# Test-time memory update, retrieval and routed expert MLP with layer norms

A Trainium2 kernel in raw Bass, and a series of changes to it. Each change is traced through the code, then its result is given.

The kernel handles 2048 tokens as four blocks of 512: it normalises them, trains a two-layer memory with one Adam-style step, retrieves through the updated weights, and passes the result through routed experts. In the training phase PE and ACT walk the lists that `wave(w)` yields, where `LAG` staggers the stages so that several blocks are in flight. PE writes products into eight PSUM banks of 512 float32 columns, ACT applies sigmoids and copies, DVE does the elementwise work and statistics, and Pool computes the reciprocal square roots. Banks and the two-slot rings `nsig1` and `nsig2` are reused from block to block. Explicit semaphores order the engines, most of them counting one increment per block, so a wait for b + 1 stands for block b being done.

## The inputs

The reference program's inputs, by name, type and shape:

~~~text
L0_attn_x: float32 [8, 256, 128]
L0_attn_Wk: float32 [128, 128]
L0_attn_bk: float32 [128]
L0_attn_Wq: float32 [128, 128]
L0_attn_bq: float32 [128]
L0_attn_Wv: float32 [128, 128]
L0_attn_bv: float32 [128]
L0_attn_Wlr: float32 [128, 1]
L0_attn_blr: float32 [1]
L0_attn_W1: float32 [128, 128]
L0_attn_b1: float32 [128]
L0_attn_W2: float32 [128, 128]
L0_attn_b2: float32 [128]
L0_ffn_ln_g: float32 [128]
L0_ffn_ln_b: float32 [128]
L0_ffn_rW: float32 [128, 8]
L0_ffn_rb: float32 [8]
L0_ffn_W1: float32 [8, 128, 256]
L0_ffn_b1: float32 [8, 256]
L0_ffn_W2: float32 [8, 256, 128]
L0_ffn_b2: float32 [8, 128]
~~~

## The kernel

This version passes the check below. Parts that the changes do not touch are left out, as marked.

~~~python
from contextlib import ExitStack
import concourse.bass as bass
from concourse import mybir
ALU = mybir.AluOpType
ACT = mybir.ActivationFunctionType
AX_X = mybir.AxisListType.X
F32 = mybir.dt.float32
F32R = mybir.dt.float32r
P = 128
BLOCK = 512
LN_EPS = 1e-5
LR = 0.01
WD = 0.01
MAX_ALR = 0.1
ADAM_EPS = 1e-8
def widths(D, E, HF):
    packs = []
    for names in ((("Wk", D), ("Wv", D), ("W1", D), ("Wlr", D), ("blr", 1), ("vectors", 7 + E * HF // D)),
                  (("W2", D), ("W2T", D), ("Wq", D), ("rW", E), ("rb", E), ("b2", D))):
        pack, first = {}, 0
        for name, width in names:
            pack[name] = (first, width)
            first += width
        packs.append((pack, first))
    return packs
def memory_and_experts(nc, x, early, late, fW1, fW2, out):
    B, S, D = x.shape
    E, H, HF = fW1.shape
    N = B * S
    T = N // P
    NB = N // BLOCK
    TB = BLOCK // P
    C = HF // P
    assert D == P and H == P and T == NB * TB
    UB = E * C
    STEPS = NB * E
    PIECES = 4
    GRAD_SCALE = 2.0 * MAX_ALR / D
    x_v = x.rearrange("b s d -> (b s) d").rearrange("(p t) d -> p t d", p=P)
    out_v = out.rearrange("b s d -> (b s) d").rearrange("(p t) d -> p t d", p=P)
    with ExitStack() as ctx:
        def sb(name, shape, dt=F32):
            return ctx.enter_context(nc.sbuf_tensor(name, shape, dt))
        def sem(name):
            return ctx.enter_context(nc.semaphore(name))
        bank = [ctx.enter_context(nc.psum_tensor(f"bank{i}", [P, BLOCK], F32)) for i in range(8)]
# ... lines 47 to 51 left out
        vT = sb("vT", [P, N])
        sig1 = sb("sig1", [P, N])
        s1 = sb("s1", [P, N])
        h1T = sb("h1T", [P, N])
        sig2 = sb("sig2", [P, N])
        s2 = sb("s2", [P, N])
        alrT = sb("alrT", [P, N])
# ... lines 59 to 64 left out
        dpT = alrT
        dz2T, dz1T = sig2, sig1
        NSIG_RING = 2
        nsig1 = sb("nsig1", [P, NSIG_RING * BLOCK])
        nsig2 = sb("nsig2", [P, NSIG_RING * BLOCK])
        r_sig1, r_h1T, r_sig2, rT = s1, xnT, s2, vT
        zT = alrT
# ... lines 72 to 78 left out
        wT = sb("wT", [TB * E, NB * P])
        b2_diag = sb("b2_diag", [TB * E, BLOCK])
        def buffers(*tensors):
            return [tensor[:, i * BLOCK:(i + 1) * BLOCK] for tensor in tensors for i in range(NB)]
        g_buf = buffers(sig1, h1T, k_tok[:].rearrange("p t d -> p (t d)"))
        G_RING = len(g_buf)
        y_tok = xnT[:].rearrange("p (t d) -> p t d", d=D)
        ident = sb("ident", [P, P])
        (early_at, early_width), (late_at, late_width) = widths(D, E, HF)
        early_sb = sb("early_sb", [P, early_width])
        late_sb = sb("late_sb", [P, late_width])
        def part(pack, at, name):
            first, width = at[name]
            return pack[:, first:first + width]
        wk_sb, wv_sb, w1_sb, wlr_b, blr_b, cols = (part(early_sb, early_at, n) for n in early_at)
        w2_sb, w2T_sb, wq_sb, rw_sb, rb_b, _ = (part(late_sb, late_at, n) for n in late_at)
        BK, BQ, BV, B1, B2, G, BB, FB1 = range(8)
        w1n, w2n = sb("w1n", [P, P]), sb("w2n", [P, P])
        adam_tmp = sb("adam_tmp", [P, 2, P])
        gb = sb("gb", [P, 2, NB])
        gbs = sb("gbs", [P, 2])
        gb_tmp = sb("gb_tmp", [P, 2])
        bn = sb("bn", [P, 2])
        stats = sb("stats", [P, T, 6])
        LX, LR_, L1, LZ, LY = range(5)
        mv = sb("mv", [P, 5, T, 2])
        vpe = sb("vpe", [P, 5, T])
        rstd = sb("rstd", [P, 5, T])
        shift = sb("shift", [P, 2, T])
        minus_half = sb("minus_half", [P, TB])
        ramp = sb("ramp", [P, TB, E])
        lg, ex, pr, eq, oh1, oh2 = (kT[:, i * T * E:(i + 1) * T * E].rearrange("p (t e) -> p t e", e=E)
                                    for i in range(6))
        w_tok = sb("w_tok", [P, T, E])
        red = kT[:, 6 * T * E:7 * T * E].rearrange("p (i t) -> p i t", t=T)
        x_in = [sem(f"x_in{i}") for i in range(NB)]
        early_in, late_in, fw1_in, fw2_in = (sem(n) for n in ("early_in", "late_in", "fw1_in", "fw2_in"))
        out_done = sem("out_done")
        zeroed, ident_ready, half_ready, table_ready, ramp_ready = (sem(n) for n in (
            "zeroed", "ident_ready", "half_ready", "table_ready", "ramp_ready"))
        b2_zeroed, b2_in, fw_hi_done, fw_lo_done = (sem(n) for n in (
            "b2_zeroed", "b2_in", "fw_hi_done", "fw_lo_done"))
        dve_step = sem("dve_step")
        vpe_ready = [sem(f"vpe_ready{i}") for i in range(5)]
        rstd_ready = [sem(f"rstd_ready{i}") for i in range(5)]
        xn_ready, k_mm, kT_ready, v_mm, z1_mm, sig1_ready, nsig1_ready = (sem(n) for n in (
            "xn_ready", "k_mm", "kT_ready", "v_mm", "z1_mm", "sig1_ready", "nsig1_ready"))
        s1_done, h1_done, hv_done, alr_mm, alr_ready, z2_mm, sig2_ready, nsig2_ready, s2_done = (sem(n) for n in (
            "s1_done", "h1_done", "hv_done", "alr_mm", "alr_ready", "z2_mm", "sig2_ready", "nsig2_ready", "s2_done"))
        e_done, m2_done, dz2_done, dh1_mm, dh1_done, m1_done, dz1_done = (
            sem(n) for n in ("e_done", "m2_done", "dz2_done", "dh1_mm", "dh1_done", "m1_done", "dz1_done"))
        tr_mm, tr_out, q_mm, qT_ready, gw2_mm, gw1_mm, w2n_ready, w1n_ready, bn_ready = (
            sem(n) for n in ("tr_mm", "tr_out", "q_mm", "qT_ready", "gw2_mm", "gw1_mm",
                             "w2n_ready", "w1n_ready", "bn_ready"))
        rz1_mm, rsig1_ready, rh1_done, rz2_mm, rsig2_ready, r_done, r_tr = (sem(n) for n in (
            "rz1_mm", "rsig1_ready", "rh1_done", "rz2_mm", "rsig2_ready", "r_done", "r_tr"))
        x1_ready, zt_ready, zt_tr, zT_ready, zhi_done, zlo_done = (
            sem(n) for n in ("x1_ready", "zt_ready", "zt_tr",
                             "zT_ready", "zhi_done", "zlo_done"))
        lg_mm, lg_shift, ex_ready, w_ready, w_tr, wT_ready = (sem(n) for n in (
            "lg_mm", "lg_shift", "ex_ready", "w_ready", "w_tr", "wT_ready"))
        rs1_done, rs2_done, shift_ready, lg_read, dp_done = (sem(n) for n in (
            "rs1_done", "rs2_done", "shift_ready", "lg_read", "dp_done"))
        h_mm, g_done, y_mm, b2_mm, init_done, acc_done, yn_done = (sem(n) for n in (
            "h_mm", "g_done", "y_mm", "b2_mm", "init_done", "acc_done", "yn_done"))
        WAVE = ["dh1", "dz2", "z2", "h1", "z1", "dz1", "gw2", "k", "gw1", "v", "alr", "x", "kp", "fw"]
        LAG = {"dh1": -1, "dz2": -1, "z2": 0, "h1": 0, "z1": 1, "dz1": -1, "gw2": -1, "k": 0, "gw1": -1,
               "v": 1, "alr": 1, "x": 3, "kp": 2, "fw": 0}
        def wave(w):
            if w == NB:
                last = NB - 1
                yield from (("dh1", last), ("dz2", last), ("q", 0), ("gw2", last), ("dz1", last), ("q", 1),
                            ("gw1", last), ("q", 2), ("q", 3))
                return
            for what in WAVE:
                b = w + LAG[what]
                if 0 <= b < NB:
                    yield what, b
        TURNS = [("x", 0), ("x", 1), ("x", 2)]
        for w in range(NB + 1):
            TURNS += [step for step in wave(w) if step[0] in ("x", "k", "h1", "dz2", "dz1")]
        PARTS = [(TB * b, TB) for b in range(NB - 1)] + [(T - TB, TB // 2), (T - TB // 2, TB // 2)]
        def part_tiles(q):
            return slice(PARTS[q][0], sum(PARTS[q]))
        def turn(kind, b):
            return TURNS.index((kind, b))
        WARM_UP = 28
        H_BANK, Y_BANK, B2_BANK = (0, 1, 5), (6, 2), 3
        AHEAD = 2
        NORM_R, RESIDUAL, NORM_Z, Y_STATS, Y_NORM, Z_LOW, LOGITS_SHIFT, ROUTE = -2, -1, 0, 1, 2, 2, 4, (5, 6)
        R_TR, Z_TR, LOGITS, EXP, W_TR, B2_TERM = -2, 2, 3, 5, 7, 8
        def due(position, slot):
            b, rest = divmod(slot - position, E)
            return b + 1 if rest == 0 and 0 <= b < NB - 1 else None
        RZ1, RZ2 = (0, 1, 2, 0), (3, 5, 6, 2)
        def tiles(b):
            return range(TB * b, TB * b + TB)
        def cut(tensor, b):
            return tensor[:, b * BLOCK:(b + 1) * BLOCK]
        def tok(tensor, b):
            return tensor[:, TB * b:TB * b + TB, :]
        def col(i):
            return cols[:, i:i + 1]
        def bank3(i):
            return bank[i][:].rearrange("p (t d) -> p t d", d=P)
        block = ctx.enter_context(nc.Block())
        @block.sync
        def _(sp):
            def load_x(b):
                sp.dma_start(tok(x_tok, b), tok(x_v, b)).then_inc(x_in[b], 16)
            load_x(0)
            sp.dma_start(early_sb[:], early).then_inc(early_in, 16)
            load_x(1)
            load_x(2)
# ... lines 193 to 208 left out
        def _(pool):
            pool.memset(ident[:], 0.0).then_inc(zeroed, 1)
            pool.wait_ge(zeroed, 1)
            pool.affine_select(out=ident[:], in_=ident[:], compare_op=ALU.not_equal, fill=1.0, base=0,
                               pattern=[[-1, P]], channel_multiplier=1).then_inc(ident_ready, 1)
            pool.memset(minus_half[:], -0.5).then_inc(half_ready, 1)
            pool.wait_ge(half_ready, 1)
            def rsqrt(ln, b, where=None):
                where = where or slice(TB * b, TB * b + TB)
                pool.wait_ge(vpe_ready[ln], b + 1)
                pool.tensor_tensor(rstd[:, ln, where], vpe[:, ln, where],
                                   minus_half[:, 0:where.stop - where.start],
                                   ALU.pow).then_inc(rstd_ready[ln], 1)
            rsqrt(LX, 0)
            rsqrt(LX, 1)
            rsqrt(LX, 2)
            rsqrt(LX, 3)
            pool.iota(ramp[:], pattern=[[0, TB], [-1, E]], base=E, channel_multiplier=0,
                      allow_small_or_imprecise_dtypes=True).then_inc(ramp_ready, 1)
            pool.memset(b2_diag[:], 0.0).then_inc(b2_zeroed, 1)
            rsqrt(LR_, 0)
            rsqrt(LZ, 0)
            rsqrt(L1, 0)
            for slot in range(-AHEAD, STEPS):
                b = due(NORM_R, slot)
                if b:
                    rsqrt(LR_, b)
                b = due(RESIDUAL, slot)
                if b:
                    rsqrt(LZ, b)
                    rsqrt(L1, b)
# ... lines 240 to 245 left out
        def _(pe):
            def mm(out_, lhsT, rhs, start=True, stop=True):
                return pe.matmul(out_, lhsT, rhs, start=start, stop=stop)
            def transposed(kind, b, pieces):
                n = turn(kind, b)
                if n:
                    pe.wait_ge(tr_out, n)
                for i in range(TB):
                    last = pe.transpose(bank[7][:, i * P:(i + 1) * P], pieces(i), ident[:])
                last.then_inc(tr_mm, 1)
            def feature_major_x(b):
                pe.wait_ge(xn_ready, b + 1)
                transposed("x", b, lambda i: xn_tok[:, TB * b + i, :])
            def token_major(kind, source, b, ready):
                pe.wait_ge(ready, b + 1)
                transposed(kind, b, lambda i: source[:, b * BLOCK + i * P:b * BLOCK + (i + 1) * P])
            def k_product(b):
                pe.wait_ge(tr_out, turn("x", b) + 1)
                if b:
                    pe.wait_ge(kT_ready, b)
                if b >= 2:
                    pe.wait_ge(alr_ready, b)
                mm(bank[1][:], wk_sb, cut(xnT, b)).then_inc(k_mm, 1)
            def q_product(b):
                pe.wait_ge(late_in, 16)
                if b:
                    pe.wait_ge(qT_ready, b)
                else:
                    pe.wait_ge(alr_ready, NB)
                mm(bank[1][:], wq_sb, cut(xnT, b)).then_inc(q_mm, 1)
            def v_product(b):
                if b:
                    pe.wait_ge(hv_done, b)
                mm(bank[2][:], wv_sb, cut(xnT, b)).then_inc(v_mm, 1)
            def alr_product(b):
                pe.wait_ge(kT_ready, max(b + 1, 2))
                if b:
                    pe.wait_ge(alr_ready, b)
                mm(bank[1][:], wlr_b, cut(xnT, b)).then_inc(alr_mm, 1)
            def z1_product(b):
                pe.wait_ge(kT_ready, b + 1)
                if b:
                    pe.wait_ge(sig1_ready, b)
                    pe.wait_ge(s1_done, b)
                mm(bank[3][:], w1_sb, cut(kT, b)).then_inc(z1_mm, 1)
            def z2_product(b):
                pe.wait_ge(h1_done, b + 1)
                if b == 0:
                    pe.wait_ge(late_in, 16)
                else:
                    pe.wait_ge(sig2_ready, b)
                    pe.wait_ge(s2_done, b)
                mm(bank[5][:], w2_sb, cut(h1T, b)).then_inc(z2_mm, 1)
            def dh1_product(b):
                pe.wait_ge(dz2_done, b + 1)
                if b:
                    pe.wait_ge(dh1_done, b)
                mm(bank[6][:], w2T_sb, cut(dz2T, b)).then_inc(dh1_mm, 1)
            def gradient(into, left, right, b, kind, done):
                pe.wait_ge(tr_out, turn(kind, b) + 1)
                for t in tiles(b):
                    last = mm(into, left[:, t, :], right[:, t, :], start=(t == 0), stop=(t == T - 1))
                if b == NB - 1:
                    last.then_inc(done, 1)
            def keep_clock(scratch, count):
                for _ in range(count):
                    pe.transpose(bank[scratch][:, 0:P], ident[:], ident[:])
            pe.wait_ge(ident_ready, 1)
            keep_clock(6, WARM_UP)
            feature_major_x(0)
            pe.wait_ge(early_in, 16)
            k_product(0)
            feature_major_x(1)
# ... lines 319 to 323 left out
            steps = {
                "dh1": dh1_product, "z2": z2_product, "v": v_product, "z1": z1_product,
                "alr": alr_product, "kp": k_product, "q": q_product, "x": feature_major_x,
                "k": lambda b: token_major("k", kT, b, kT_ready),
                "h1": lambda b: token_major("h1", h1T, b, h1_done),
                "dz2": lambda b: token_major("dz2", dz2T, b, dz2_done),
                "dz1": lambda b: token_major("dz1", dz1T, b, dz1_done),
                "gw2": lambda b: gradient(bank[0][:, 0:P], h1_tok, dz2_tok, b, "dz2", gw2_mm),
                "gw1": lambda b: gradient(bank[4][:, 0:P], k_tok, dz1_tok, b, "dz1", gw1_mm),
            }
            for w in range(NB + 1):
                for what, b in wave(w):
                    if what in steps:
                        steps[what](b)
            def rz1_product(b):
                if b == 0:
                    pe.wait_ge(w1n_ready, 1)
                pe.wait_ge(qT_ready, 1 if b == 0 else NB)
                if b == 2:
                    pe.wait_ge(hv_done, NB)
                if b == NB - 1:
                    pe.wait_ge(rs1_done, 1)
                mm(bank[RZ1[b]][:], w1n[:], cut(qT, b)).then_inc(rz1_mm, 1)
            def rz2_product(b):
                pe.wait_ge(rh1_done, b + 1)
                if b == 0:
                    pe.wait_ge(w2n_ready, 1)
                    pe.wait_ge(dh1_done, NB)
                if b == NB - 1:
                    pe.wait_ge(rs1_done, 3)
                mm(bank[RZ2[b]][:], w2n[:], cut(r_h1T, b)).then_inc(rz2_mm, 1)
            def r_transpose(b):
                pe.wait_ge(r_done, b + 1)
                if b:
                    pe.wait_ge(lg_read, b)
                for i in range(TB):
                    last = pe.transpose(bank[4][:, i * P:(i + 1) * P],
                                        rT[:, b * BLOCK + i * P:b * BLOCK + (i + 1) * P], ident[:])
                last.then_inc(r_tr, 1)
            def z_transpose(b):
                pe.wait_ge(zt_ready, b + 1)
                if b:
                    pe.wait_ge(zhi_done, b)
                    pe.wait_ge(wT_ready, b)
                else:
                    pe.wait_ge(dh1_done, NB)
                for i, t in enumerate(tiles(b)):
                    last = pe.transpose(bank[7][:, i * P:(i + 1) * P], zt_tok[:, t, :], ident[:])
                last.then_inc(zt_tr, 1)
            def logits(b):
                pe.wait_ge(zT_ready, b + 1)
                pe.wait_ge(x1_ready, b + 1)
                for i, t in enumerate(tiles(b)):
                    last = mm(bank[4][:, i * E:(i + 1) * E], zT[:, t * P:(t + 1) * P], rw_sb)
                last.then_inc(lg_mm, 1)
            def w_transpose(b):
                pe.wait_ge(w_ready, b + 1)
                pe.wait_ge(zhi_done, b + 1)
                pe.transpose(bank[7][0:TB * E, 0:P], w_tok[:, TB * b:TB * b + TB, :].rearrange("p t e -> p (t e)"),
                             ident[:]).then_inc(w_tr, 1)
            def b2_term(b):
                if b == 0:
                    pe.wait_ge(b2_in, 16 * TB)
                    pe.wait_ge(rs2_done, 1)
                else:
                    pe.wait_ge(init_done, b)
                pe.wait_ge(wT_ready, b + 1)
                mm(bank[B2_BANK][:], wT[:, b * P:(b + 1) * P], b2_diag[:]).then_inc(b2_mm, 1)
# ... lines 392 to 405 left out
            logits(0)
            def product3(into, w_hi, w_lo, a_hi, a_lo, start, stop):
                mm(into, w_hi, a_hi, start=start, stop=False)
                mm(into, w_lo, a_hi, start=False, stop=False)
                return mm(into, w_hi, a_lo, start=False, stop=stop)
            def hidden(n):
                j, i = divmod(n, UB)
                s = slice(i * P, (i + 1) * P)
                if i == 0:
                    pe.wait_ge(zhi_done, j + 1)
                    pe.wait_ge(zlo_done, j + 1)
                if n >= len(H_BANK):
                    pe.wait_ge(g_done, n - len(H_BANK) + 1)
                product3(bank[H_BANK[n % len(H_BANK)]][:], fW1_hi[:, s], fW1_lo[:, s], cut(z_hi, j), cut(z_lo, j),
                         True, True).then_inc(h_mm, 1)
            def output(m):
                e = m % E
                into = bank[Y_BANK[m % len(Y_BANK)]]
                pe.wait_ge(g_done, C * m + C)
                if m >= len(Y_BANK):
                    pe.wait_ge(acc_done, m - len(Y_BANK) + 1)
                for i in range(TB):
                    for c in range(C):
                        last = mm(into[:, i * P:(i + 1) * P], g_buf[(C * m + c) % G_RING][:, i * P:(i + 1) * P],
                                  fW2_sb[:, (e * C + c) * H:(e * C + c + 1) * H], start=(c == 0), stop=(c == C - 1))
                last.then_inc(y_mm, 1)
# ... lines 432 to 448 left out
                if due(R_TR, slot):
                    r_transpose(due(R_TR, slot))
                if due(Z_TR, slot):
                    z_transpose(due(Z_TR, slot))
                if due(LOGITS, slot):
                    logits(due(LOGITS, slot))
                if due(W_TR, slot):
                    w_transpose(due(W_TR, slot))
        @block.scalar
        def _(act):
            def copy(dst, src, s, **kw):
                act.activation(dst, src, ACT.Identity, **kw).then_inc(s, 1)
            def sigmoid(b, product, source, into, bias, s):
                act.wait_ge(product, b + 1)
                act.activation(cut(into, b), source[:], ACT.Sigmoid, bias=bias).then_inc(s, 1)
            def one_less(b, sig, into, ready, read, s):
                slot = b % NSIG_RING
                act.wait_ge(ready, b + 1)
                if b >= NSIG_RING:
                    act.wait_ge(read, b - NSIG_RING + 1)
                act.activation(into[:, slot * BLOCK:(slot + 1) * BLOCK], cut(sig, b), ACT.Identity,
                               scale=-1.0, bias=1.0).then_inc(s, 1)
            def transposed(kind, b, into):
                n = turn(kind, b)
                act.wait_ge(tr_mm, n + 1)
                act.activation(into, bank3(7), ACT.Identity).then_inc(tr_out, 1)
            def xnT_out(b):
                transposed("x", b, cut(xnT, b).rearrange("p (t d) -> p t d", d=P))
            def kT_out(b):
                act.wait_ge(k_mm, b + 1)
                copy(cut(kT, b), bank[1][:], kT_ready, bias=col(BK))
            def sig1_out(b):
                sigmoid(b, z1_mm, bank[3], sig1, col(B1), sig1_ready)
                one_less(b, sig1, nsig1, sig1_ready, dz1_done, nsig1_ready)
            def sig2_out(b):
                sigmoid(b, z2_mm, bank[5], sig2, col(B2), sig2_ready)
                one_less(b, sig2, nsig2, sig2_ready, dz2_done, nsig2_ready)
            def fw1_high(piece):
                if piece == 0:
                    act.wait_ge(fw1_in, 16)
                s = slice(piece * E * HF // PIECES, (piece + 1) * E * HF // PIECES)
                copy(fW1_hi[:, s], fW_raw[:, s], fw_hi_done)
            def qT_out(b):
                act.wait_ge(q_mm, b + 1)
                copy(cut(qT, b), bank[1][:], qT_ready, bias=col(BQ))
            def alr_out(b):
                sigmoid(b, alr_mm, bank[1], alrT, blr_b, alr_ready)
            act.wait_ge(half_ready, 1)
            act.activation(gb_tmp[:, 0:1], minus_half[:, 0:1], ACT.Sigmoid).then_inc(table_ready, 1)
            xnT_out(0)
            act.wait_ge(early_in, 16)
            kT_out(0)
            xnT_out(1)
# ... lines 502 to 505 left out
            steps = {
# ... lines 507 to 509 left out
                "h1": lambda b: transposed("h1", b, tok(h1_tok, b)),
                "dz2": lambda b: transposed("dz2", b, tok(dz2_tok, b)),
                "dz1": lambda b: transposed("dz1", b, tok(dz1_tok, b)),
            }
            for w in range(NB + 1):
                for what, b in wave(w):
                    if what in steps:
                        steps[what](b)
            def rsig1_out(b):
                if b == 0:
                    act.wait_ge(bn_ready, 1)
                    act.wait_ge(dz1_done, NB)
                sigmoid(b, rz1_mm, bank[RZ1[b]], r_sig1, bn[:, 0:1], rsig1_ready)
            def rsig2_out(b):
                sigmoid(b, rz2_mm, bank[RZ2[b]], r_sig2, bn[:, 1:2], rsig2_ready)
            def zT_out(b):
                act.wait_ge(zt_tr, b + 1)
                copy(cut(zT, b), bank[7][:], zT_ready, scale=col(G), bias=col(BB))
                copy(cut(z_hi, b), bank[7][:], zhi_done, scale=col(G), bias=col(BB))
            def exponentials(b):
                act.wait_ge(lg_shift, b + 1)
                act.activation(tok(ex, b), tok(lg, b), ACT.Exp).then_inc(ex_ready, 1)
            def wT_out(b):
                act.wait_ge(w_tr, b + 1)
                copy(wT[:, b * P:(b + 1) * P], bank[7][0:TB * E, 0:P], wT_ready)
            rsig1_out(0)
# ... lines 536 to 544 left out
            def gelu(n):
                act.wait_ge(h_mm, n + 1)
                if n >= G_RING:
                    act.wait_ge(y_mm, (n - G_RING) // C + 1)
                act.activation(g_buf[n % G_RING], bank[H_BANK[n % len(H_BANK)]][:], ACT.Gelu,
                               bias=col(FB1 + n % UB)).then_inc(g_done, 1)
            for slot in range(-AHEAD, STEPS):
                if slot + AHEAD < STEPS:
# ... lines 553 to 563 left out
        def _(dve):
            steps = [0]
            def step(ins):
                ins.then_inc(dve_step, 1)
                steps[0] += 1
                return steps[0]
            def link(ins):
                count = step(ins)
                yield
                dve.wait_ge(dve_step, count)
            def run(*pieces):
                pieces = list(pieces)
                while pieces:
                    pieces = [p for p in pieces if next(p, "end") != "end"]
            def advance(pieces, count):
                for _ in range(count):
                    next(pieces, None)
            def span(b):
                return slice(TB * b, TB * b + TB)
            def statistics(ln, where, source):
                for i, t in enumerate(where):
                    last = dve.bn_stats(stats[:, t, :], source(i, t))
                yield from link(last)
                for t in where:
                    last = dve.bn_aggr(mv[:, ln, t, :], stats[:, t, :])
                yield from link(last)
            def plus_eps(ln, where):
                dve.tensor_scalar(vpe[:, ln, where], mv[:, ln, where, 1], LN_EPS, None,
                                  ALU.add).then_inc(vpe_ready[ln], 1)
            def normalise(ln, b, into, source, scale):
                for t in tiles(b):
                    last = dve.tensor_scalar(into[:, t, :], source[:, t, :], mv[:, ln, t, 0:1],
                                             scale[:, t:t + 1], ALU.subtract, ALU.mult)
                return last
            def x_stats(b):
                dve.wait_ge(x_in[b], 16)
                run(statistics(LX, tiles(b), lambda i, t: x_tok[:, t, :]))
                plus_eps(LX, span(b))
            def x_norm(b):
                dve.wait_ge(rstd_ready[LX], b + 1)
                normalise(LX, b, xn_tok, x_tok, rstd[:, LX, :]).then_inc(xn_ready, 1)
            def layer1(b):
                dve.wait_ge(sig1_ready, b + 1)
                dve.scalar_tensor_tensor(out=cut(s1, b), in0=bank[3][:], scalar=col(B1),
                                         in1=cut(sig1, b), op0=ALU.add, op1=ALU.mult).then_inc(s1_done, 1)
                dve.wait_ge(s1_done, b + 1)
                dve.tensor_tensor(cut(h1T, b), cut(s1, b), cut(kT, b), ALU.add).then_inc(h1_done, 1)
            def ring(tensor, b):
                slot = b % NSIG_RING
                return tensor[:, slot * BLOCK:(slot + 1) * BLOCK]
            def layer1_slope(b):
                dve.wait_ge(nsig1_ready, b + 1)
                dve.scalar_tensor_tensor(out=ring(nsig1, b), in0=cut(s1, b), scalar=1.0, in1=ring(nsig1, b),
                                         op0=ALU.subtract, op1=ALU.mult).then_inc(m1_done, 1)
            def target(b):
                dve.wait_ge(v_mm, b + 1)
                dve.wait_ge(h1_done, b + 1)
                dve.scalar_tensor_tensor(out=cut(hvT, b), in0=bank[2][:], scalar=col(BV), in1=cut(h1T, b),
                                         op0=ALU.add, op1=ALU.subtract).then_inc(hv_done, 1)
            def layer2(b):
                dve.wait_ge(sig2_ready, b + 1)
                dve.scalar_tensor_tensor(out=cut(s2, b), in0=bank[5][:], scalar=col(B2),
                                         in1=cut(sig2, b), op0=ALU.add, op1=ALU.mult).then_inc(s2_done, 1)
                dve.wait_ge(s2_done, b + 1)
                dve.wait_ge(hv_done, b + 1)
                dve.tensor_tensor(cut(eT, b), cut(hvT, b), cut(s2, b), ALU.subtract).then_inc(e_done, 1)
                dve.wait_ge(nsig2_ready, b + 1)
                dve.scalar_tensor_tensor(out=ring(nsig2, b), in0=cut(s2, b), scalar=1.0, in1=ring(nsig2, b),
                                         op0=ALU.subtract, op1=ALU.mult).then_inc(m2_done, 1)
                dve.wait_ge(e_done, b + 1)
                dve.wait_ge(alr_ready, b + 1)
                dve.scalar_tensor_tensor(out=cut(dpT, b), in0=cut(eT, b), scalar=-GRAD_SCALE,
                                         in1=cut(alrT, b), op0=ALU.mult, op1=ALU.mult).then_inc(dp_done, 1)
                dve.wait_ge(dp_done, b + 1)
                dve.wait_ge(m2_done, b + 1)
                dve.scalar_tensor_tensor(out=cut(dz2T, b), in0=ring(nsig2, b), scalar=1.0, in1=cut(dpT, b),
                                         op0=ALU.add, op1=ALU.mult,
                                         accum_out=gb[:, 1, b:b + 1]).then_inc(dz2_done, 1)
            def fw1_low(piece):
                dve.wait_ge(fw_hi_done, piece + 1)
                s = slice(piece * E * HF // PIECES, (piece + 1) * E * HF // PIECES)
                dve.tensor_tensor(fW1_lo[:, s], fW_raw[:, s], fW1_hi[:, s].bitcast(F32),
                                  ALU.subtract).then_inc(fw_lo_done, 1)
            def layer1_back(b):
                dve.wait_ge(dh1_mm, b + 1)
                dve.tensor_tensor(cut(dh1T, b), bank[6][:], cut(dpT, b), ALU.add).then_inc(dh1_done, 1)
                dve.wait_ge(dh1_done, b + 1)
                dve.wait_ge(m1_done, b + 1)
                dve.scalar_tensor_tensor(out=cut(dz1T, b), in0=ring(nsig1, b), scalar=1.0, in1=cut(dh1T, b),
                                         op0=ALU.add, op1=ALU.mult,
                                         accum_out=gb[:, 0, b:b + 1]).then_inc(dz1_done, 1)
            def adam(new, old, g, tmp, rcp, ready):
                yield from link(dve.tensor_scalar(tmp, g, -1.0, ADAM_EPS, ALU.mult, ALU.add))
                yield from link(dve.scalar_tensor_tensor(out=tmp, in0=g, scalar=ADAM_EPS, in1=tmp, op0=ALU.add,
                                              op1=ALU.max))
                yield from link(dve.reciprocal(rcp, tmp))
                yield from link(dve.scalar_tensor_tensor(out=tmp, in0=g, scalar=-LR, in1=rcp, op0=ALU.mult, op1=ALU.mult))
                last = dve.scalar_tensor_tensor(out=new, in0=old, scalar=1.0 - LR * WD, in1=tmp,
                                                op0=ALU.mult, op1=ALU.add)
                last.then_inc(ready, 1)
            x_stats(0)
            x_stats(1)
# ... lines 666 to 669 left out
            x_norm(2)
            dve.wait_ge(early_in, 16)
            for w in range(NB + 1):
                if w < NB:
# ... lines 674 to 687 left out
            run(adam(w2n[:], w2_sb, bank[0][:, 0:P], adam_tmp[:, 0, :], adam_tmp[:, 1, :], w2n_ready))
            dve.wait_ge(dz1_done, NB)
            run(link(dve.tensor_reduce(gbs[:], gb[:], AX_X, ALU.add)))
            dve.wait_ge(w2n_ready, 1)
# ... lines 692 to 695 left out
            def retrieve1(b):
                dve.wait_ge(rsig1_ready, b + 1)
                dve.scalar_tensor_tensor(out=cut(r_sig1, b), in0=bank[RZ1[b]][:], scalar=bn[:, 0:1],
                                         in1=cut(r_sig1, b), op0=ALU.add, op1=ALU.mult).then_inc(rs1_done, 1)
                dve.wait_ge(rs1_done, b + 1)
                dve.wait_ge(qT_ready, b + 1)
                dve.tensor_tensor(cut(r_h1T, b), cut(r_sig1, b), cut(qT, b), ALU.add).then_inc(rh1_done, 1)
            def retrieve2(b):
                dve.wait_ge(rsig2_ready, b + 1)
                dve.scalar_tensor_tensor(out=cut(r_sig2, b), in0=bank[RZ2[b]][:], scalar=bn[:, 1:2],
                                         in1=cut(r_sig2, b), op0=ALU.add, op1=ALU.mult).then_inc(rs2_done, 1)
                dve.wait_ge(rs2_done, b + 1)
                dve.tensor_tensor(cut(rT, b), cut(r_sig2, b), cut(r_h1T, b), ALU.add).then_inc(r_done, 1)
            def norm_r(b):
                dve.wait_ge(r_tr, b + 1)
                yield from statistics(LR_, tiles(b), lambda i, t: bank[4][:, i * P:(i + 1) * P])
                plus_eps(LR_, span(b))
            def residual(b):
# ... lines 714 to 719 left out
                dve.tensor_tensor(shift[:, 0, span(b)], mv[:, LR_, span(b), 0], rstd[:, LR_, span(b)],
                                  ALU.mult).then_inc(shift_ready, 1)
                yield
                dve.wait_ge(x1_ready, b + 1)
                yield from statistics(L1, tiles(b), lambda i, t: x1_tok[:, t, :])
                dve.tensor_scalar(vpe[:, LZ, span(b)], mv[:, L1, span(b), 1], 1.0 + LN_EPS, LN_EPS * LN_EPS,
                                  ALU.mult, ALU.add).then_inc(vpe_ready[LZ], 1)
                plus_eps(L1, span(b))
            def norm_z(b):
                dve.wait_ge(rstd_ready[LZ], b + 1)
                normalise(L1, b, zt_tok, x1_tok, rstd[:, LZ, :]).then_inc(zt_ready, 1)
            def z_low(b):
                dve.wait_ge(zhi_done, b + 1)
                dve.tensor_tensor(cut(z_lo, b), cut(zT, b), cut(z_hi, b).bitcast(F32),
                                  ALU.subtract).then_inc(zlo_done, 1)
            def wide(v):
                return v.unsqueeze(2).to_broadcast([P, TB, E])
            def small(i, b):
                return red[:, i, span(b)]
            MX, SM, RS, M1, F1, M2, F2, DN = range(8)
            def shift_logits(b):
                if b == 0:
                    dve.wait_ge(ramp_ready, 1)
                dve.wait_ge(lg_mm, b + 1)
                dve.tensor_tensor(tok(lg, b), bank[4][:, 0:TB * E].rearrange("p (t e) -> p t e", e=E),
                                  rb_b.unsqueeze(1).to_broadcast([P, TB, E]), ALU.add).then_inc(lg_read, 1)
                yield
                dve.wait_ge(lg_read, b + 1)
                yield from link(dve.tensor_reduce(small(MX, b), tok(lg, b), AX_X, ALU.max))
                dve.tensor_tensor(tok(lg, b), tok(lg, b), wide(small(MX, b)),
                                  ALU.subtract).then_inc(lg_shift, 1)
            def route(b):
# ... lines 752 to 754 left out
                def chain(ins):
                    done["chain"] = step(ins)
                def side(make, *operands, **kw):
                    if "side" in done:
                        dve.wait_ge(dve_step, done["side"])
                    done["side"] = step(make(*operands, **kw))
                def chained():
                    yield
                    dve.wait_ge(dve_step, done["chain"])
# ... lines 764 to 797 left out
                dve.wait_ge(dve_step, done["side"])
                dve.tensor_tensor(tok(w_tok, b), p, first, ALU.mult).then_inc(w_ready, 1)
            def start_sum(j):
                dve.wait_ge(b2_mm, j + 1)
                dve.wait_ge(rstd_ready[L1], j + 1)
                for i, t in enumerate(tiles(j)):
                    last = dve.scalar_tensor_tensor(out=y_tok[:, t, :], in0=x1_tok[:, t, :],
                                                    scalar=rstd[:, L1, t:t + 1],
                                                    in1=bank[B2_BANK][:, i * P:(i + 1) * P],
                                                    op0=ALU.mult, op1=ALU.add)
                last.then_inc(init_done, 1)
# ... lines 809 to 822 left out
            def y_stats(q):
                first, count = PARTS[q]
                dve.wait_ge(acc_done, (first // TB + 1) * E)
                yield from statistics(LY, range(first, first + count), lambda i, t: y_tok[:, t, :])
                plus_eps(LY, part_tiles(q))
# ... lines 828 to 882 left out
_OUTS = [((8, 256, 128), 'float32')]
def kernel(**inputs):
# ... lines 885 to 889 left out
    E, D, HF = a["ffn_W1"].shape
# ... lines 891 to 903 left out
    for name, value in (("x", a["attn_x"]), ("early", early), ("late", late), ("fW1", a["ffn_W1"]),
# ... lines 905 to 907 left out
        args.append(nc.dram_tensor(f"in_{name}_dram", value.shape, _mybir.dt.from_np(value.dtype),
                                   kind="ExternalInput").ap())
    for i, (shape, dtype) in enumerate(_OUTS):
        dt = _mybir.dt.from_np(_np.dtype(dtype))
        args.append(nc.dram_tensor(f"out_{i}_dram", shape, dt, kind="ExternalOutput").ap())
# ... lines 913 to 916 left out
~~~

## The check

Each version is built for the chip and then run in the instruction-level simulator with its race detector on. The run must end, and the outputs must be finite and agree with the reference within bounds. A version can fail by a data race (a PSUM bank conflict among them), a semaphore race, a deadlock, NaN or inf, wrong values, a read of memory that it has not written, or a refusal by the build. The simulator fills memory that was never written with NaN and refuses most reads of bytes that still belong to an earlier tile.

## Change 1, to the kernel above

~~~diff
--- before.py
+++ after.py
@@ -293,7 +293,7 @@
                 if b == 0:
                     pe.wait_ge(late_in, 16)
                 else:
-                    pe.wait_ge(sig2_ready, b)
+                    pe.wait_ge(nsig2_ready, b)
                     pe.wait_ge(s2_done, b)
                 mm(bank[5][:], w2_sb, cut(h1T, b)).then_inc(z2_mm, 1)
             def dh1_product(b):
~~~

In `z2_product`, for every block after the first, the wait before the matmul overwrites `bank[5]` moves from `sig2_ready` to `nsig2_ready` at the same count. Two things are to be checked: whether `nsig2_ready` at `b` implies that the sigmoid's read of `bank[5]` for the previous block has finished, and whether no `dz2_done` count that `one_less` needs first depends on the `z2_product` being held.

`sig2_out` puts two instructions on ACT: the sigmoid, which reads `bank[5]` and increments `sig2_ready`, and `one_less`, which opens with `act.wait_ge(ready, b + 1)` on `sig2_ready` and increments `nsig2_ready` once. While `z2_product(b)` is held, sigmoid b still lacks its `z2_mm` count of b + 1, so `sig2_ready` cannot pass b. Count b of `nsig2_ready` therefore comes from blocks 0 to b - 1, and `one_less(b - 1)` began only after all b sigmoids had finished. The ACT read is over, and `s2_done` at b still covers the DVE read.

With `NSIG_RING = 2` and four blocks, `z2_product(3)` needs `one_less(2)`, which waits for `dz2_done` at 1. `"dh1"` heads `WAVE` with lag -1 and `"z2"` has lag 0, so in wave b PE passes `dh1_product(b - 1)` first, which waits for `dz2_done` at b. Each `layer2` awaits `nsig2_ready` at b + 1 before raising `dz2_done`. On reaching `z2_product(b)`, PE finds the awaited count already there for b = 1, 2 and 3, so the wait closes no circle.

Verdict: it passes the check.

Result: the version passed the check.

## Change 2, on top of change 1

~~~diff
--- before.py
+++ after.py
@@ -99,6 +99,7 @@
         gbs = sb("gbs", [P, 2])
         gb_tmp = sb("gb_tmp", [P, 2])
         bn = sb("bn", [P, 2])
+        neg_b = sb("neg_b", [P, 2])
         stats = sb("stats", [P, T, 6])
         LX, LR_, L1, LZ, LY = range(5)
         mv = sb("mv", [P, 5, T, 2])
@@ -121,8 +122,8 @@
         dve_step = sem("dve_step")
         vpe_ready = [sem(f"vpe_ready{i}") for i in range(5)]
         rstd_ready = [sem(f"rstd_ready{i}") for i in range(5)]
-        xn_ready, k_mm, kT_ready, v_mm, z1_mm, sig1_ready, nsig1_ready = (sem(n) for n in (
-            "xn_ready", "k_mm", "kT_ready", "v_mm", "z1_mm", "sig1_ready", "nsig1_ready"))
+        xn_ready, k_mm, kT_ready, v_mm, z1_mm, sig1_ready, nsig1_ready, neg_b_ready = (sem(n) for n in (
+            "xn_ready", "k_mm", "kT_ready", "v_mm", "z1_mm", "sig1_ready", "nsig1_ready", "neg_b_ready"))
         s1_done, h1_done, hv_done, alr_mm, alr_ready, z2_mm, sig2_ready, nsig2_ready, s2_done = (sem(n) for n in (
             "s1_done", "h1_done", "hv_done", "alr_mm", "alr_ready", "z2_mm", "sig2_ready", "nsig2_ready", "s2_done"))
         e_done, m2_done, dz2_done, dh1_mm, dh1_done, m1_done, dz1_done = (
@@ -145,15 +146,12 @@
         LAG = {"dh1": -1, "dz2": -1, "z2": 0, "h1": 0, "z1": 1, "dz1": -1, "gw2": -1, "k": 0, "gw1": -1,
                "v": 1, "alr": 1, "x": 3, "kp": 2, "fw": 0}
         def wave(w):
-            if w == NB:
-                last = NB - 1
-                yield from (("dh1", last), ("dz2", last), ("q", 0), ("gw2", last), ("dz1", last), ("q", 1),
-                            ("gw1", last), ("q", 2), ("q", 3))
-                return
             for what in WAVE:
                 b = w + LAG[what]
                 if 0 <= b < NB:
                     yield what, b
+                if w == NB and what in ("dz2", "gw2", "dz1", "gw1"):
+                    yield "q", {"dz2": 0, "gw2": 1, "dz1": 2, "gw1": 3}[what]
         TURNS = [("x", 0), ("x", 1), ("x", 2)]
         for w in range(NB + 1):
             TURNS += [step for step in wave(w) if step[0] in ("x", "k", "h1", "dz2", "dz1")]
@@ -221,6 +219,8 @@
                                    ALU.pow).then_inc(rstd_ready[ln], 1)
             rsqrt(LX, 0)
             rsqrt(LX, 1)
+            pool.wait_ge(early_in, 16)
+            pool.tensor_scalar(neg_b[:], cols[:, B1:B1 + 2], -1.0, None, ALU.mult).then_inc(neg_b_ready, 1)
             rsqrt(LX, 2)
             rsqrt(LX, 3)
             pool.iota(ramp[:], pattern=[[0, TB], [-1, E]], base=E, channel_multiplier=0,
@@ -264,7 +264,7 @@
                 if b:
                     pe.wait_ge(kT_ready, b)
                 if b >= 2:
-                    pe.wait_ge(alr_ready, b)
+                    pe.wait_ge(alr_ready, b - 1)
                 mm(bank[1][:], wk_sb, cut(xnT, b)).then_inc(k_mm, 1)
             def q_product(b):
                 pe.wait_ge(late_in, 16)
@@ -278,14 +278,14 @@
                     pe.wait_ge(hv_done, b)
                 mm(bank[2][:], wv_sb, cut(xnT, b)).then_inc(v_mm, 1)
             def alr_product(b):
-                pe.wait_ge(kT_ready, max(b + 1, 2))
+                pe.wait_ge(kT_ready, min(b + 2, NB))
                 if b:
                     pe.wait_ge(alr_ready, b)
                 mm(bank[1][:], wlr_b, cut(xnT, b)).then_inc(alr_mm, 1)
             def z1_product(b):
                 pe.wait_ge(kT_ready, b + 1)
                 if b:
-                    pe.wait_ge(sig1_ready, b)
+                    pe.wait_ge(nsig1_ready, b)
                     pe.wait_ge(s1_done, b)
                 mm(bank[3][:], w1_sb, cut(kT, b)).then_inc(z1_mm, 1)
             def z2_product(b):
@@ -338,7 +338,7 @@
             def rz1_product(b):
                 if b == 0:
                     pe.wait_ge(w1n_ready, 1)
-                pe.wait_ge(qT_ready, 1 if b == 0 else NB)
+                pe.wait_ge(qT_ready, b + 1)
                 if b == 2:
                     pe.wait_ge(hv_done, NB)
                 if b == NB - 1:
@@ -461,13 +461,14 @@
             def sigmoid(b, product, source, into, bias, s):
                 act.wait_ge(product, b + 1)
                 act.activation(cut(into, b), source[:], ACT.Sigmoid, bias=bias).then_inc(s, 1)
-            def one_less(b, sig, into, ready, read, s):
+            def one_less_sigmoid(b, source, into, bias, read, s):
                 slot = b % NSIG_RING
-                act.wait_ge(ready, b + 1)
+                if b == 0:
+                    act.wait_ge(neg_b_ready, 1)
                 if b >= NSIG_RING:
                     act.wait_ge(read, b - NSIG_RING + 1)
-                act.activation(into[:, slot * BLOCK:(slot + 1) * BLOCK], cut(sig, b), ACT.Identity,
-                               scale=-1.0, bias=1.0).then_inc(s, 1)
+                act.activation(into[:, slot * BLOCK:(slot + 1) * BLOCK], source[:], ACT.Sigmoid,
+                               scale=-1.0, bias=bias).then_inc(s, 1)
             def transposed(kind, b, into):
                 n = turn(kind, b)
                 act.wait_ge(tr_mm, n + 1)
@@ -479,10 +480,10 @@
                 copy(cut(kT, b), bank[1][:], kT_ready, bias=col(BK))
             def sig1_out(b):
                 sigmoid(b, z1_mm, bank[3], sig1, col(B1), sig1_ready)
-                one_less(b, sig1, nsig1, sig1_ready, dz1_done, nsig1_ready)
+                one_less_sigmoid(b, bank[3], nsig1, neg_b[:, 0:1], dz1_done, nsig1_ready)
             def sig2_out(b):
                 sigmoid(b, z2_mm, bank[5], sig2, col(B2), sig2_ready)
-                one_less(b, sig2, nsig2, sig2_ready, dz2_done, nsig2_ready)
+                one_less_sigmoid(b, bank[5], nsig2, neg_b[:, 1:2], dz2_done, nsig2_ready)
             def fw1_high(piece):
                 if piece == 0:
                     act.wait_ge(fw1_in, 16)
~~~

The change computes `nsig1` and `nsig2` as sigmoids straight from PSUM with the negated biases `neg_b`, interleaves the "q" steps into the last wave, and alters several PE waits. Two things are to be checked: whether every `kT_ready` count awaited in `alr_product` comes from a `k_product` issued earlier on PE, and whether `alr_out` has read `bank[1]` before `k_product` overwrites it.

`alr_product(1)` now awaits `kT_ready` at `min(b + 2, NB)` = 3. Wave 0 takes "alr" at block 1 and "kp" at block 2, and `WAVE` lists "alr" first, so `k_product(2)`, the source of count 3, stands behind that wait on PE: a deadlock. `k_product(2)` also waits for `alr_ready` only at 1, so none of its waits covers `alr_out(1)`'s read of `bank[1]`. `wave(4)` yields "q" as 0, 2, 1, 3, yet `q_product(2)` awaits `qT_ready` at 2.

A break in block 0 comes before all of these. `sig1_out(0)` now reads `bank[3]` twice: the first sigmoid increments `sig1_ready`, the second only `nsig1_ready`. `layer1(0)` on DVE waits for `sig1_ready` at 1 and reads `bank[3]` as `in0`, while ACT proceeds to its second read. Nothing orders these two; the Trainium skill's PSUM page counts two engines' reads of one bank and quadrant as a collision.

It is met first because `z2_product(0)`, ahead of `alr_product(1)` in wave 0, needs `h1_done` from `layer1(0)`. `layer2` meets the same race on `bank[5]` later.

Verdict: it fails with a data race.

Result: the version failed with a data race.

~~~text
PsumBankConflict: PSUM bank conflict (core 0): DVE READ(bank3) and the earlier Activation READ(bank3) both use PSUM bank 3, partitions 0-31, and nothing orders them: the earlier instruction is Activation instruction #6 and engine DVE is only synchronized with Activation instructions through #5. Two engines may not access one 2048-byte PSUM bank within the same 32-partition quadrant at the same time, reads included and whether or not their bytes overlap (here partitions 0-127 on Activation and 0-127 on DVE): the bank is one single-ported RAM per partition and the hardware does not arbitrate. On trn2 the NEFF runs to completion and NRT reports TRAINIUM_NC_ERROR_TYPE_PSUM_COLLISION (NRT_EXEC_COMPLETED_WITH_ERR, code 1004), a colliding read can return corrupted data and a colliding Activation or DVE write is mostly dropped; measured for every pairing of a PE write, an Activation read or write and a DVE read or write in one block, clean across quadrants and across banks. Order the two with a semaphore wait, or put them on different banks. (neuron-cc's scheduler fences such pairs, in a pass concourse does not run; Tile serializes the accesses to each PSUM bank.)
[cut]
~~~

## Change 3, to the kernel above

~~~diff
--- before.py
+++ after.py
@@ -285,7 +285,7 @@
             def z1_product(b):
                 pe.wait_ge(kT_ready, b + 1)
                 if b:
-                    pe.wait_ge(sig1_ready, b)
+                    pe.wait_ge(nsig1_ready, b)
                     pe.wait_ge(s1_done, b)
                 mm(bank[3][:], w1_sb, cut(kT, b)).then_inc(z1_mm, 1)
             def z2_product(b):
~~~

In `z1_product`, for every block after the first, the wait before the matmul overwrites `bank[3]` moves from `sig1_ready` to `nsig1_ready` at the same count. Two things are to be checked: whether no `dz1_done` count that `one_less` needs first depends on the `z1_product` being held, and whether `nsig1_ready` at `b` implies that the sigmoid's read of `bank[3]` for the previous block has finished.

`z1_product(1)` and `z1_product(2)` need `one_less(0)` and `one_less(1)`, which have no `dz1_done` wait because `NSIG_RING = 2`. `z1_product(3)` needs `one_less(2)`, which waits for `dz1_done` at 2 - 2 + 1 = 1. Lag 1 puts `z1_product(3)` in wave 2, while lag -1 puts "dz1" of block 0 in wave 1, where `token_major` makes PE wait for `dz1_done` at 1. That count has arrived before PE reaches the held product. `one_less` directly follows the sigmoid in `sig1_out`, so its only other need is `sig1_ready` at b, the count that the replaced wait asked for. No circle closes.

The sigmoid on `bank[3]` increments `sig1_ready`, and `one_less` starts with `act.wait_ge(ready, b + 1)` on it. While `z1_product(b)` is held, sigmoid b lacks `z1_mm` at b + 1, so `one_less(b)` cannot contribute. Count b of `nsig1_ready` means blocks 0 to b - 1, and `one_less(b - 1)` waited for b finished sigmoids. ACT is done with the bank, and `s1_done` at b keeps covering the DVE read in `layer1`.

Verdict: it passes the check.

Result: the version passed the check.
